# A change to a kernel

A Trainium2 kernel in raw Bass. Each change is traced through the code before it is run; then its result is given, and at the end why.

## The inputs

From the reference program:

~~~python
kernel_name = 'mk_cond_resid_d4_seqx_r4_aca9e0'
~~~

The reference program's inputs, by name, type and shape:

~~~text
x: float32 [64, 64, 512]
itok_B_1_198: int32 [64]
itok_B_0_7: int32 [64]
fside_8xS_0: float32 [8, 64]
L0_cond_weights: float32 [200, 64, 64]
L1_cond_weights: float32 [8, 64, 64]
L2_cond_weights: float32 [8, 64, 64]
L3_cond_Wg: float32 [512, 2048]
L3_cond_Wu: float32 [512, 2048]
L3_cond_Wd: float32 [2048, 512]
L3_cond_Ag: float32 [8, 512, 16]
L3_cond_Bg: float32 [8, 16, 2048]
L3_cond_Au: float32 [8, 512, 16]
L3_cond_Bu: float32 [8, 16, 2048]
L3_cond_Ad: float32 [8, 2048, 16]
L3_cond_Bd: float32 [8, 16, 512]
~~~

## The kernel

This version passes the check below. Parts that the changes do not touch are left out, as marked.

~~~python
from contextlib import ExitStack
import concourse.bass as bass
from concourse import mybir
F32 = mybir.dt.float32
F32R = mybir.dt.float32r
I32 = mybir.dt.int32
U32 = mybir.dt.uint32
ALU = mybir.AluOpType
ACT = mybir.ActivationFunctionType
P = 128
SAMPLES, C, T = 64, 64, 512
ADAPTERS, RANK = 8, 16
HIDDEN = 2048
KC = T // P
BLOCKS = HIDDEN // P
PAIRS = SAMPLES // 2
QUARTERS = 4
QP = PAIRS // QUARTERS
TP = QP // 2
TOK = TP * P
SUPER = BLOCKS // 2
UNITS = BLOCKS + 1
A11, S1, A12, S2, A22_T3, S3, A22 = range(7)
S4 = A22_T3
KH = 2 * TOK
WH = 2 * P
DOWN_COLS = T + P
# ... lines 28 to 30 left out
TURNS_FROM = 5
WARM_UP = (10, 14, 10)
SUBJECTS = 200
# ... lines 34 to 40 stand in the diff
    with ExitStack() as ctx:
        def sb(name, shape, dt=F32):
            return ctx.enter_context(nc.sbuf_tensor(name, shape, dt))
        def bank(name):
            return ctx.enter_context(nc.psum_tensor(name, [P, 512], F32))
        def sem(name):
            return ctx.enter_context(nc.semaphore(name))
        xo_hi = sb("xo_hi", [P, 7, KH], F32R)
        xo_lo = sb("xo_lo", [P, 7, KH], F32R)
        acc = sb("acc", [P, 2, QP, T])
        u = sb("u", [P, 2, 2 * TOK], F32R)
        vacc = sb("vacc", [P, 2, TOK])
# ... lines 53 to 55 left out
        wd_raw = sb("wd_raw", [P, 2, DOWN_COLS])
# ... lines 57 to 59 left out
        g0 = sb("g0", [P, TOK])
        g1 = sb("g1", [P, TOK])
        up0 = sb("up0", [P, TOK])
        up1 = sb("up1", [P, TOK])
# ... lines 64 to 66 left out
        st_lo = sb("st_lo", [P, 7, WH])
        st_a21 = sb("st_a21", [P, WH])
# ... lines 69 to 75 left out
        pattern = sb("pattern", [P, 2, 4 * RANK])
        sel = sb("sel", [P, TP, 2, 2, 4 * RANK], F32R)
        ints = sb("ints", [P, 2, SAMPLES], I32)
        adf = sb("adf", [P, SAMPLES])
        pair_ad = sb("pair_ad", [P, PAIRS])
# ... lines 81 to 88 stand in the diff
        r_int = sb("r_int", [P, RANK], I32)
        r_int2 = sb("r_int2", [P, RANK], I32)
        idx_w = sb("idx_w", [P, PAIRS, 2], I32)
        idx_b = sb("idx_b", [P, PAIRS], I32)
        table = sb("table", [P, 8])
        px = bank("px")
        py = bank("py")
        pz = bank("pz")
        pd = [bank(f"pd{i}") for i in range(4)]
        pv = bank("pv")
        def four(ap):
            return ap.rearrange("p (j n) -> p j n", j=TP)
# ... lines 101 to 104 left out
        ea_four = [four(acc[:, 1, t, :]) for t in range(2)]
        eb_four = [four(acc[:, 1, 2 + t, :]) for t in range(2)]
        f_four = [four(acc[:, 1, 4 + t, :]) for t in range(2)]
# ... lines 108 to 116 stand in the diff
        layer_banks = pd + [px, py, pv, pz]
        turn_banks = [py, pv, py, pv]
        ints_in = sem("ints_in")
        bias_in = sem("bias_in")
        e0_in = sem("e0_in")
# ... lines 122 to 124 left out
        e_out = sem("e_out")
        oe_in = [sem(f"oe_in{i}") for i in range(2)]
# ... lines 127 to 131 left out
        bias_done = sem("bias_done")
        b_hi_done = sem("b_hi_done")
        b_lo_done = sem("b_lo_done")
# ... lines 135 to 146 stand in the diff
        o_a1_done = sem("o_a1_done")
        o_a2_kept = sem("o_a2_kept")
        o_s1_sum = sem("o_s1_sum")
        o_s2_sum = sem("o_s2_sum")
        o_s3_sum = sem("o_s3_sum")
        o_s4_sum = sem("o_s4_sum")
        o_hi = [sem(f"o_hi{k}") for k in range(7)]
        o_done = [sem(f"o_done{k}") for k in range(7)]
# ... lines 155 to 174 left out
        w_done = [sem(f"w_done{g}") for g in range(4)]
# ... lines 176 to 187 left out
        s1_kept = sem("s1_kept")
# ... lines 189 to 201 left out
        down_add = sem("down_add")
        ua_hi_done = sem("ua_hi_done")
        ua_done = sem("ua_done")
        sel_done = sem("sel_done")
        sel_mm = sem("sel_mm")
# ... lines 207 to 267 left out
        def _(sp):
            def load_x(q, t):
                src = x[16 * q + 8 * t:16 * q + 8 * t + 8].rearrange("(q s) c t -> (s c) q t", s=2)
                sp.dma_start(acc[:, q % 2, TP * t:TP * (t + 1), :], src).then_inc(x_in[q % 2][t], 16)
            def load_weights(n):
# ... lines 273 to 278 stand in the diff
                sp.dma_start(wd_raw[:, n % 2, :], w_dn[n % BLOCKS]).then_inc(dn_in[n % 2], 16)
            def load_b(k):
                slots, cols = piece(k)
                for before in range(k):
                    if set(range(7)[piece(before)[0]]) & set(range(7)[slots]):
                        sp.wait_ge(b_out[before], piece_out(before))
                sp.dma_start(st_lo[:, slots, :].rearrange("p g n -> p (g n)"), b_rows[:, cols]
                             ).then_inc(b_in[k], 16)
# ... lines 287 to 300 left out
            def store_last_pairs():
                q = QUARTERS - 1
                for p in range(TP, QP):
                    first = 2 * (QP * q + p)
                    sp.wait_ge(y_add, q * QP + p + 1)
                    sp.dma_start(out[first:first + 2].rearrange("s c t -> (s c) t"), acc[:, q % 2, p, :]
                                 ).then_inc(y_out[q % 2][1], 16)
            def store_y(q, t):
                first = 16 * q + 8 * t
# ... lines 310 to 329 stand in the diff
            store_b(0)
            load_b(1)
            sp.wait_ge(o_done[S4], 1)
            load_down(0)
            load_down(1)
            for q, b in units():
# ... lines 336 to 357 left out
                if (q, b) == (0, BDN_AT - 1):
                    for half in range(2):
                        sp.wait_ge(xops_out[half], TP * 64)
                    sp.dma_start(st_lo[:, 0:2, :].rearrange("p k n -> p (k n)"), bd_rows).then_inc(bdn_in, 16)
# ... lines 362 to 364 left out
                if b == BLOCKS - 1 and q + 1 < QUARTERS:
                    for half in range(2):
# ... lines 367 to 381 stand in the diff
                for half in range(2):
                    sp.wait_ge(y_out[half][t], (1 + TP if t and half == (QUARTERS - 1) % 2 else 2) * 16)
            for k in range(PIECES):
                sp.wait_ge(b_out[k], piece_out(k))
            sp.wait_ge(e_out, 2 * 16)
        @block.gpsimd
        def _(gp):
            chain = [0]
            def link(ins):
                chain[0] += 1
                ins.then_inc(pool_step, 1)
                gp.wait_ge(pool_step, chain[0])
            def gather_rows(dst, rows_of, rows, semaphore):
                gp.indirect_dma_start(out=dst, out_offset=None, in_=rows_of,
                                      in_offset=bass.IndirectOffsetOnAxis(ap=rows.bitcast(U32), axis=0)
                                      ).then_inc(semaphore, 16)
# ... lines 398 to 408 left out
            def low(dst, src_raw, src_hi):
                return gp.tensor_tensor(dst, src_raw, src_hi, ALU.subtract)
            gp.iota(p_int[:, 0:1], [[0, 1]], base=0, channel_multiplier=1).then_inc(consts, 1)
            gp.iota(r_int[:, :], [[1, RANK]], base=P, channel_multiplier=-1).then_inc(consts, 1)
            link(gp.memset(ident[:, :], 0.0))
            gp.affine_select(out=ident[:, :], in_=ident[:, :], compare_op=ALU.not_equal, fill=1.0, base=0,
                             pattern=[[-1, P]], channel_multiplier=1).then_inc(consts, 1)
            gp.wait_ge(idx_done, 1)
# ... lines 417 to 433 stand in the diff
                low(part(st_lo[:, slots, :]), st_lo[:, slots, :], part(st_hi[:, slots, :])).then_inc(b_lo_done, 1)
            def down_low(n):
                gp.wait_ge(dn_hi_done, n + 1)
                low(wd_lo[:, n % 2, :], wd_raw[:, n % 2, :], wd_hi[:, n % 2, :]).then_inc(dn_done, 1)
            def h_low(q, b, t):
                gp.wait_ge(h_hi_done[t], blocks_done(q, b))
                low(h_lo[:, t, b % 2, :], (g1 if t else g0)[:, :], h_hi[:, t, b % 2, :]).then_inc(h_lo_done[t], 1)
# ... lines 441 to 475 left out
        def _(act):
            def copy(dst, src):
                return act.activation(dst, src, ACT.Copy)
            def weights_high(n, g):
                lo, hi = GROUPS[g]
                act.wait_ge(t_done, 4 * n + (1, 3, 2, 4)[g])
                src = w_raw[:, :, g, :] if g < 3 else w_raw[:, 1:2, 3, :]
                copy(wg_hi[:, lo:hi, :], src).then_inc(w_hi_done[g], 1)
            def down_high(n):
                act.wait_ge(dn_in[n % 2], (n // 2 + 1) * 16)
                copy(wd_hi[:, n % 2, :], wd_raw[:, n % 2, :]).then_inc(dn_hi_done, 1)
            def b_high(k):
                slots, _ = piece(k)
                act.wait_ge(b_in[k], 16)
                copy(part(st_hi[:, slots, :]), st_lo[:, slots, :]).then_inc(b_hi_done, 1)
            def add_bias(dst, psum, pair):
# ... lines 492 to 522 stand in the diff
                    act.wait_ge(bdown_mm, q * QP + TP * t)
                copy(v_parts(q, t)[0], vacc[:, t, :]).then_inc(v_hi_done, 1)
            def ua_high(q, t, m):
                src = ((g0, up0), (g1, up1))[t][m]
                if q:
                    act.wait_ge(down_mm, 5 * (phase(q - 1, SUPER - 1, t) + 1))
# ... lines 529 to 537 left out
            for q, b in units():
                n = unit(q, b)
                last = n + 1 == QUARTERS * UNITS
# ... lines 541 to 558 left out
                copy(g0[:, :], px[:, :]).then_inc(s1_kept, 1)
                act.wait_ge(p5_mm, n + 1)
                if b == 0:
                    act.wait_ge(ua_done, 4 * q + 4)
# ... lines 563 to 574 stand in the diff
                    if turns(q, j) > 1:
                        for half in range(2):
# ... lines 577 to 648 left out
        def _(dve):
            chain = [0]
            def link(ins):
                chain[0] += 1
                ins.then_inc(dve_step, 1)
                dve.wait_ge(dve_step, chain[0])
            def gather_numbers():
# ... lines 656 to 660 left out
                for s in range(2):
                    rows = slice(s * C, (s + 1) * C)
# ... lines 663 to 666 left out
                dve.tensor_scalar(idx_w[:, :, 0], pair_su[:, :], float(C), p_f[:, 5:6], ALU.mult, ALU.add)
                dve.tensor_scalar(idx_w[:, :, 1], pair_ad[:, :], float(C), p_f[:, 6:7], ALU.mult, ALU.add
                                  ).then_inc(idx_done, 1)
            def block_numbers():
# ... lines 671 to 695 stand in the diff
                    for term in (part, part + 2):
                        dve.tensor_scalar(pattern[:, part, term * RANK:(term + 1) * RANK], r_int2[:, :],
                                          0.0, None, ALU.is_equal)
                link(dve.tensor_scalar(onehot[:, :], adf[:, :], p_f[:, 0:1], None, ALU.is_equal))
            def sums(n):
                raw_w, to = (lambda g: w_raw[:, 0, g, :]), (lambda g: w_raw[:, 1, g, :])
                dve.wait_ge(raw_in, (n + 1) * 16)
                dve.tensor_tensor(to(0), raw_w(3), raw_w(0), ALU.subtract).then_inc(t_done, 1)
                dve.tensor_tensor(to(2), raw_w(2), raw_w(3), ALU.subtract).then_inc(t_done, 1)
                dve.wait_ge(t_done, 4 * n + 1)
                dve.tensor_tensor(to(1), raw_w(2), to(0), ALU.subtract).then_inc(t_done, 1)
                dve.wait_ge(t_done, 4 * n + 3)
                dve.tensor_tensor(to(3), raw_w(1), to(1), ALU.subtract).then_inc(t_done, 1)
            def weights_low(n, g):
                lo, hi = GROUPS[g]
                src = w_raw[:, :, g, :] if g < 3 else w_raw[:, 1:2, 3, :]
                dve.wait_ge(w_hi_done[g], n + 1)
                dve.tensor_tensor(wg_lo[:, lo:hi, :], src, wg_hi[:, lo:hi, :], ALU.subtract).then_inc(w_done[g], 1)
            def b_low(k):
                slots, _ = piece(k)
# ... lines 716 to 732 stand in the diff
            dve.tensor_scalar(p_int[:, 2:3], p0, 63, None, ALU.bitwise_and)
            link(dve.tensor_scalar(p_int[:, 5:6], p0, 6, None, ALU.logical_shift_right))
# ... lines 735 to 757 stand in the diff
                    xo_lo[:, A11:A12 + 1:2, :].rearrange("p k (c n) -> p k c n", c=2)[:, :, :, j * P:(j + 1) * P],
                    pd[j][:, :].rearrange("p (k c n) -> p k c n", k=2, c=2),
# ... lines 760 to 799 stand in the diff
                dve.wait_ge(turn_kept, g)
                dve.tensor_tensor(a(S1), st_a21[:, :], a(A22), ALU.add).then_inc(s1_summed, 1)
                dve.tensor_tensor(a(S3), a(A11), st_a21[:, :], ALU.subtract)
                dve.wait_ge(s1_summed, g)
                dve.tensor_tensor(a(S2), a(S1), a(A11), ALU.subtract).then_inc(s2_summed, 1)
                dve.wait_ge(s2_summed, g)
                dve.tensor_tensor(a(S4), a(A12), a(S2), ALU.subtract).then_inc(turn_summed, 1)
# ... lines 807 to 810 left out
            def add_down(q, m, t):
                d = phase(q, m, t)
                for r, j in enumerate(order(d)):
                    dve.wait_ge(down_mm, 5 * d + r + 1)
                    if j == 4:
                        if m == 0:
                            ins = dve.tensor_copy(vacc[:, t, :], pv[:, :])
                        else:
                            ins = dve.tensor_tensor(vacc[:, t, :], pv[:, :], vacc[:, t, :], ALU.add)
                    else:
                        dst = acc[:, q % 2, TP * t + j, :]
                        ins = dve.tensor_tensor(dst, pd[j][:, :], dst, ALU.add)
# ... lines 823 to 825 left out
            def v_mask(q, t):
                first = 2 * (q * QP + TP * t)
                dve.wait_ge(down_add, added(phase(q, SUPER - 1, t), 4))
                v3 = vacc[:, t, :].rearrange("p (s c) -> p s c", c=C)
                dve.tensor_tensor(
                    v3, v3, onehot[:, first:first + 2 * TP].unsqueeze(2).to_broadcast([P, 2 * TP, C]),
                    ALU.mult).then_inc(v_masked, 1)
            def v_low(q, t):
# ... lines 834 to 841 stand in the diff
            def ua_low(q, t, m, nth):
# ... lines 843 to 858 stand in the diff
                    dve.tensor_tensor(
                        u[:, m, t * TOK:(t + 1) * TOK].rearrange("p (j s c) -> p j s c", j=TP, s=2),
# ... lines 861 to 871 stand in the diff
                if b == -1 and q:
# ... lines 873 to 879 stand in the diff
                    e = made(q, i)
                    dve.wait_ge(e_mm, e)
                    if e > 1:
                        dve.wait_ge(layer_mm, e - 1)
# ... lines 884 to 890 stand in the diff
                    token_low(q, parts_at(q, b))
                dve.wait_ge(p7_mm, n + 1)
                dve.wait_ge(s5_kept, n + 1)
                dve.tensor_tensor(up1[:, :], px[:, :], up1[:, :], ALU.add).then_inc(u3_done, 1)
# ... lines 895 to 900 left out
                if b >= 0:
# ... lines 902 to 906 left out
                    dve.tensor_tensor(up1[:, :], pz[:, :], up1[:, :], ALU.add).then_inc(c22_done, 1)
# ... lines 908 to 911 left out
                    dve.tensor_tensor(g1[:, :], g1[:, :], up1[:, :], ALU.mult).then_inc(h_done[1], 1)
                    if not last:
# ... lines 914 to 926 stand in the diff
                    if last:
                        v_low(q, phase_at[2])
                if b == BLOCKS - 1 and q + 1 < QUARTERS:
# ... lines 930 to 935 left out
        def _(pe):
# ... lines 937 to 955 left out
            def warm_up(count):
                for _ in range(count):
                    pe.matmul(px[:, 0:P], ident[:, :], ident[:, :], start=True, stop=True)
            def turn(par, t, j, psum):
                for c in range(KC):
                    ins = pe.transpose(psum[:, c * P:(c + 1) * P], acc[:, par, TP * t + j, c * P:(c + 1) * P],
                                       ident[:, :])
                return ins
# ... lines 964 to 996 left out
            def select(q, t):
                pe.wait_ge(ua_done, 4 * q + 2 * (t + 1))
                for j in range(TP):
                    pe.wait_ge(sel_done, q * QP + TP * t + j + 1)
                    for m, psum in enumerate(((py, pz), (pd[0], pd[1]))[t]):
                        for part, ua in enumerate((h_hi, h_lo)):
                            ins = pe.matmul(psum[:, j * P:(j + 1) * P],
                                            sel[:, j, part].rearrange("p s e -> p (s e)"),
                                            ua[:, t, m, j * P:(j + 1) * P], start=(part == 0), stop=(part == 1))
                    ins.then_inc(sel_mm, 1)
            def finish(q, t):
                pe.wait_ge(v_done, 2 * q + t + 1)
                vs = v_parts(q, t)
                for j in range(TP):
                    cols = slice(j * P, (j + 1) * P)
                    if t and q + 1 < QUARTERS:
                        pe.wait_ge(y_add, q * QP + j + 1)
                    elif t:
                        pe.wait_ge(down_add, added(phase(q, SUPER - 1, 1), j))
                    elif q + 1 == QUARTERS and j == TP - 1:
                        pe.wait_ge(y_add, q * QP + 1)
                    for i, (vp, w) in enumerate(((vs[0], bdn_hi), (vs[0], bdn_lo), (vs[1], bdn_hi))):
                        ins = pe.matmul(finish_bank(q, t, j)[:, :], vp[:, cols], w[:, :], start=(i == 0), stop=(i == 2))
                    ins.then_inc(bdown_mm, 1)
            pe.wait_ge(consts, 3)
            warm_up(WARM_UP[0])
            pe.wait_ge(e0_in, 2 * 16)
            pe.wait_ge(e2_done, 1)
# ... lines 1025 to 1062 stand in the diff
            for q, b in units():
                n = unit(q, b)
                i = pair_at(q, b)
                j = turn_at(q, b)
                adapters = b == -1
                first = n == 0
                pe.wait_ge(w_done[0], n + 1)
# ... lines 1070 to 1083 stand in the diff
                    pe.wait_ge(u_done, 4 * q + 1)
                elif n:
                    pe.wait_ge(c12_done, n)
                else:
                    pe.wait_ge(o_a2_kept, TP)
# ... lines 1089 to 1132 left out
                if b == 0:
                    if q:
                        pe.wait_ge(y_add, (q - 1) * QP + TP)
                    select(q, 1)
                pe.wait_ge(s5_kept, n + 1)
                if adapters:
                    tokens_ready(q, S4)
                ins = product(py, S4, False, True)
# ... lines 1141 to 1149 stand in the diff
                    pe.wait_ge(u_done, 4 * q + 4)
                    lora(pz, b, 1, 1, start=True).then_inc(lora22_mm, 1)
                pe.wait_ge(w_done[3], n + 1)
                pe.wait_ge(u3_done, n + 1)
                if adapters:
                    tokens_ready(q, A22)
                ins = product(px, A22, False, True)
                if not adapters:
# ... lines 1158 to 1163 stand in the diff
                if b == 0 and q:
                    pe.wait_ge(u_done, 4 * q + 4)
                    finish(q - 1, 1)
# ... lines 1167 to 1174 left out
def kernel(x, itok_B_1_198, itok_B_0_7, fside_8xS_0, L0_cond_weights, L1_cond_weights, L2_cond_weights,
# ... lines 1176 to 1180 left out
    def a(v):
        return np.asarray(v)
# ... lines 1183 to 1191 left out
    def adapters_out(w):
        return a(w).reshape(P, BLOCKS, 1, P)
    def in_half(w, s):
        rows = np.zeros((w.shape[0], C, 2, C), w.dtype)
# ... lines 1196 to 1211 stand in the diff
            [a(L3_cond_Wd).reshape(BLOCKS, P, T),
             a(L3_cond_Ad).reshape(ADAPTERS, BLOCKS, P, RANK).transpose(1, 2, 0, 3).reshape(BLOCKS, P, P)], axis=2),
        "b_rows": np.concatenate([adapters_out(L3_cond_Bg), adapters_out(L3_cond_Bu)], axis=2).reshape(P, -1),
        "bd_rows": a(L3_cond_Bd).reshape(P, T),
    }
    arrays = {name: np.ascontiguousarray(v) for name, v in arrays.items()}
    nc = bacc.Bacc("TRN2", target_bir_lowering=False, num_devices=1)
    t = {name: nc.dram_tensor(name, v.shape, mybir.dt.from_np(v.dtype), kind="ExternalInput").ap()
# ... lines 1220 to 1225 stand in the diff
~~~

## The check

Each version is built for the chip and then run in the instruction-level simulator with its race detector on. The run must end, and the outputs must be finite and agree with the reference within bounds. A version can fail by a data race, a semaphore race, a deadlock, NaN or inf, wrong values, a read of memory that it has not written, or a refusal by the build. The simulator fills memory that was never written with NaN and refuses most reads of bytes that still belong to an earlier tile. The race detector takes semaphore waits and drains, with what follows from them, as order. Queue order serves between TensorE's matmuls and transposes, except in the row-tile case below; on another engine it does not order a compute instruction's write after an earlier compute instruction's read, whatever the distance. It also counts as data races, when nothing orders them, two engines on one PSUM bank and 32-partition quadrant, reads included; two matmuls from different row tiles of one tiling mode into one bank and quadrant; and two Pool instructions in which different Q7 cores both read or both write the same 16 partitions, the cores being counted from each operand's start partition. A wait on an engine's compute instruction covers its earlier compute instructions. Most reads of SBUF or PSUM bytes last written under another tensor's name are refused, padding included.

## Change 1, to the kernel above

~~~diff
--- before.py
+++ after.py
@@ -34,7 +34,7 @@
 BW = 4 * P
 PIECES = SUPER - 1
 BDN_AT = 14
-def cond_resid_kernel(nc, x, subject, adapter, w0_rows, w1_pairs, w2_rows, bias_t, w_gu, w_dn, b_rows, bd_rows, out):
+def cond_resid_kernel(nc, x, subject, adapter, w0_rows, w1_pairs, w2_rows, bias_pairs, w_gu, w_dn, b_rows, bd_rows, out):
     b_table = [nc.dram_tensor(f"b_table{m}", (2 * P, BW), F32).ap() for m in range(SUPER)]
     e_table = nc.dram_tensor("e_table", (2 * ADAPTERS * C, P), F32).ap()
     xops = nc.dram_tensor("xops", (2, 7, P, KH), F32).ap()
@@ -81,8 +81,6 @@
         pair_su = sb("pair_su", [P, PAIRS])
         onehot = sb("onehot", [P, SAMPLES])
         bias = sb("bias", [P, PAIRS])
-        bias_n = sb("bias_n", [P, PAIRS])
-        bias_src = sb("bias_src", [P, ADAPTERS])
         p_int = sb("p_int", [P, 8], I32)
         p_f = sb("p_f", [P, 8])
         half_mask = sb("half_mask", [P, 2])
@@ -108,9 +106,16 @@
         w1_four = four(acc[:, 1, 6, :])
         w2_four = four(acc[:, 1, 7, 0:TP * C])
         e2_four = four(acc[:, 1, 7, TP * C:2 * TP * C])
-        es_four = vacc[:, :, :].rearrange("p a n -> p (a n)")[:, 0:3 * TP * C].rearrange("p (j n) -> p j n", j=TP)
-        eye_two = up1[:, 0:C]
-        a2_raw = [acc[:, 1, i, :] for i in (0, 1, 6, 7)]
+        vacc_all = vacc[:, :, :].rearrange("p a n -> p (a n)")
+        es_four = four(vacc_all[:, 0:3 * TP * C])
+        bias_src = vacc_all[:, 3 * TP * C:3 * TP * C + P]
+        eye_two = st_a21[:, 0:C]
+        eq_first = four(st_a21[:, C:2 * C])
+        eq_row = st_a21[:, 2 * C:2 * C + PAIRS]
+        pick = [a[:, :].rearrange("p (j n) -> p j n", j=TP) for a in (g0, g1, up0, up1)] \
+            + [four(wd_raw[:, i, 0:T]) for i in range(2)] \
+            + [four(st_lo[:, 4:6, :].rearrange("p k n -> p (k n)")), four(g0[:, :])]
+        a2_raw = [acc[:, 1, i:i + 2, :].rearrange("p a n -> p (a n)") for i in (0, 6)]
         s_raw = {S1: acc[:, 1, 2:4, :].rearrange("p a n -> p (a n)"), S2: acc[:, 1, 4:6, :].rearrange("p a n -> p (a n)"),
                  S3: vacc[:, :, :].rearrange("p a n -> p (a n)"),
                  S4: wd_raw[:, :, :].rearrange("p a n -> p (a n)")[:, 0:KH]}
@@ -135,12 +140,16 @@
         bdn_hi_done = sem("bdn_hi_done")
         bdn_done = sem("bdn_done")
         e2_done = sem("e2_done")
+        eq_done = sem("eq_done")
+        bias_mm = sem("bias_mm")
+        pick_made = sem("pick_made")
+        pick_mm = sem("pick_mm")
+        eb_done = sem("eb_done")
         oe_mm = sem("oe_mm")
         oe_add = sem("oe_add")
         of_mm = sem("of_mm")
         of_add = sem("of_add")
         o_layer_mm = sem("o_layer_mm")
-        o_layer_v = sem("o_layer_v")
         o_layer_a = sem("o_layer_a")
         o_turn = sem("o_turn")
         o_a1_hi = sem("o_a1_hi")
@@ -273,6 +282,10 @@
                 b = n % UNITS - 1
                 sp.dma_start(w_raw[:, 0, :, :].rearrange("p g n -> p (g n)"), w_gu[b if b >= 0 else BLOCKS]
                              ).then_inc(raw_in, 16)
+            def next_weights(n):
+                for g in range(4):
+                    sp.wait_ge(w_done[g], n + 2)
+                load_weights(n + 2)
             def load_down(n):
                 if n >= 2:
                     sp.wait_ge(dn_done, n - 1)
@@ -310,20 +323,19 @@
                 sp.wait_ge(y_add, q * QP + TP * (t + 1))
                 sp.dma_start(out[first:first + 8].rearrange("(q s) c t -> (s c) q t", s=2),
                              acc[:, q % 2, TP * t:TP * (t + 1), :]).then_inc(y_out[q % 2][t], 16)
-            sp.dma_start(w1_four, w1_pairs.rearrange("j p n -> p j n")).then_inc(e0_in, 16)
-            sp.dma_start(w2_four, w2_rows.rearrange("(j p) n -> p j n", p=P)).then_inc(e0_in, 16)
             sp.dma_start(ints[:, 0, :], subject.partition_broadcast(P)).then_inc(ints_in, 16)
             sp.dma_start(ints[:, 1, :], adapter.partition_broadcast(P)).then_inc(ints_in, 16)
+            sp.dma_start(w2_four, w2_rows.rearrange("p (j n) -> p j n", j=TP)).then_inc(e0_in, 16)
+            sp.dma_start(w1_four, w1_pairs.rearrange("p (j n) -> p j n", j=TP)).then_inc(e0_in, 16)
+            sp.dma_start(bias_src, bias_pairs).then_inc(bias_in, 16)
             load_x(0, 0)
             load_weights(0)
-            for s in range(2):
-                sp.dma_start(bias_src[s * C:(s + 1) * C, :], bias_t).then_inc(bias_in, 16)
+            load_x(0, 1)
+            load_b(0)
             sp.wait_ge(oe_add, 1)
             for s in range(2):
                 sp.dma_start(e_table[s * ADAPTERS * C:(s + 1) * ADAPTERS * C].rearrange("(j p) n -> p j n", p=P),
                              es_four[:, :, (1 - s) * C:(1 - s) * C + P]).then_inc(e_out, 16)
-            load_x(0, 1)
-            load_b(0)
             for g in range(4):
                 sp.wait_ge(w_done[g], 1)
             load_weights(1)
@@ -367,15 +379,15 @@
                         sp.wait_ge(xops_out[half], TP * (q + 1) * 64)
                     for done, k in ((p1_mm, A11), (p5_mm, S1), (p6_mm, S2), (p2_mm, A12), (p7_mm, S3), (p3_mm, S4),
                                     (p4_mm, A22)):
+                        if k == A22:
+                            next_weights(n)
                         sp.wait_ge(done, n + 1)
                         for g, xo in enumerate((xo_hi, xo_lo)):
                             sp.dma_start(raw(xo[:, k, :]), xops[g, k]).then_inc(xop_in[k], 16)
                     load_down(blocks_done(q, b))
                     load_down(blocks_done(q, b) + 1)
-                if n + 2 < QUARTERS * UNITS:
-                    for g in range(4):
-                        sp.wait_ge(w_done[g], n + 2)
-                    load_weights(n + 2)
+                elif n + 2 < QUARTERS * UNITS:
+                    next_weights(n)
             store_y(QUARTERS - 1, 0)
             store_last_pairs()
             for t in range(2):
@@ -417,17 +429,11 @@
             for t in range(2):
                 for j in range(TP):
                     gather_rows(ea_four[t][:, j, :], w0_rows, idx_w[:, TP * t + j, 0:1], oe_in[t])
-                if t == 0:
-                    gp.wait_ge(e_out, 2 * 16)
-                for j in range(TP):
-                    gather_rows(eb_four[t][:, j, :], e_table, idx_w[:, TP * t + j, 1:2], oe_in[t])
-            for k in (S2, S4):
-                gp.wait_ge(o_hi[k], 1)
-                low(xo_lo[:, k, :], s_raw[k], xo_hi[:, k, :]).then_inc(o_done[k], 1)
             gp.wait_ge(idx_b_done, 1)
             gp.wait_ge(b_out[0], piece_out(0))
             for t in range(2):
                 gather_b(0, 0, t)
+            gp.wait_ge(e_out, 2 * 16)
             def b_low(k):
                 slots, _ = piece(k)
                 gp.wait_ge(b_hi_done, k + 1)
@@ -492,31 +498,28 @@
                 return act.activation(dst, psum, ACT.Identity, bias=bias[:, pair:pair + 1])
             act.wait_ge(consts, 3)
             act.activation(table[:, :], ident[:, 0:8], ACT.Silu)
+            act.wait_ge(bias_mm, 1)
+            copy(bias[:, :], py[:, 0:PAIRS]).then_inc(bias_done, 1)
             for g in (0, 2, 1, 3):
                 weights_high(0, g)
+            b_high(0)
             act.wait_ge(bias_done, 1)
-            for p in (1, 3):
-                act.wait_ge(o_layer_mm, p + 1)
-                add_bias(acc[:, 0, p, :], layer_banks[p][:, :], p).then_inc(o_layer_a, 1)
-            for j in range(TP):
-                act.wait_ge(o_turn, j + 1)
-                copy(xo_hi[:, A11:A12 + 1:2, :].rearrange("p k (c n) -> p k c n", c=2)[:, :, :, j * P:(j + 1) * P],
-                     pd[j][:, :].rearrange("p (k c n) -> p k c n", k=2, c=2)).then_inc(o_a1_hi, 1)
-            b_high(0)
-            for p in (5, 7):
-                act.wait_ge(o_layer_mm, p + 1)
-                add_bias(acc[:, 0, p, :], layer_banks[p][:, :], p).then_inc(o_layer_a, 1)
-            for j in range(TP):
-                act.wait_ge(o_turn, TP + j + 1)
-                copy(a2_raw[j], turn_banks[j][:, :]).then_inc(o_a2_kept, 1)
+            for t in range(2):
+                for p in range(TP * t, TP * (t + 1)):
+                    act.wait_ge(o_layer_mm, p + 1)
+                    add_bias(acc[:, 0, p, :], layer_banks[p][:, :], p).then_inc(o_layer_a, 1)
+                for j in range(TP):
+                    act.wait_ge(o_turn, TP * t + j + 1)
+                    if t == 0:
+                        copy(xo_hi[:, A11:A12 + 1:2, :].rearrange("p k (c n) -> p k c n", c=2)[:, :, :, j * P:(j + 1) * P],
+                             pd[j][:, :].rearrange("p (k c n) -> p k c n", k=2, c=2)).then_inc(o_a1_hi, 1)
+                    else:
+                        copy(acc[:, 1, :, j * P:(j + 1) * P].rearrange("p (k c) n -> p k c n", c=2)[:, 0:4:3],
+                             turn_banks[j][:, :].rearrange("p (k c n) -> p k c n", k=2, c=2)).then_inc(o_a2_kept, 1)
             for k, summed in ((S1, o_s1_sum), (S2, o_s2_sum), (S3, o_s3_sum), (S4, o_s4_sum)):
-                act.wait_ge(summed, TP)
+                act.wait_ge(summed, 2 if k == S1 else TP)
                 copy(xo_hi[:, k, :], s_raw[k]).then_inc(o_hi[k], 1)
-            act.wait_ge(o_a2_kept, TP)
-            for j in range(TP):
-                ins = copy(xo_hi[:, A22, :].rearrange("p (c n) -> p c n", c=2)[:, :, j * P:(j + 1) * P],
-                           a2_raw[j][:, WH:2 * WH].rearrange("p (c n) -> p c n", c=2))
-            ins.then_inc(o_hi[A22], 1)
+            copy(xo_hi[:, A22, :], a2_raw[1]).then_inc(o_hi[A22], 1)
             def v_high(q, t):
                 act.wait_ge(v_masked, 2 * q + t + 1)
                 if q + 1 < QUARTERS:
@@ -563,12 +566,14 @@
                 elif n:
                     act.wait_ge(h_done[1], blocks_done(q, b - 1))
                 copy(up1[:, :], py[:, :]).then_inc(s5_kept, 1)
-                if not last:
+                if not last and b > 0:
                     weights_high(n + 1, 0)
                 act.wait_ge(p6_mm, n + 1)
                 if b != 0 and n:
                     act.wait_ge(h_done[0], blocks_done(q, b - 1))
                 copy(up0[:, :], px[:, :]).then_inc(s2_kept, 1)
+                if not last and b <= 0:
+                    weights_high(n + 1, 0)
                 j = turn_at(q, b)
                 if j is not None:
                     act.wait_ge(turn_mm, turns(q, j))
@@ -671,25 +676,23 @@
                 dve.tensor_scalar(p_int[:, 1:2], p0, 4, None, ALU.logical_shift_right)
                 dve.tensor_scalar(p_int[:, 3:4], p0, 5, 1, ALU.logical_shift_right, ALU.bitwise_and)
                 dve.tensor_scalar(r_int2[:, :], r_int[:, :], 15, None, ALU.bitwise_and)
-                dve.tensor_copy(adf[:, :], ints[:, 1, :])
                 link(dve.tensor_scalar(p_int[:, 4:5], p0, 15, None, ALU.bitwise_and))
                 dve.tensor_copy(p_f[:, 0:1], p_int[:, 1:2])
                 link(dve.tensor_scalar(p_f[:, 2:3], p_int[:, 3:4], float(P), None, ALU.mult))
                 link(dve.tensor_tensor(p_f[:, 3:4], p_f[:, 2:3], p_int[:, 4:5], ALU.add))
                 dve.tensor_scalar(idx_b[:, :], pair_ad[:, :], float(RANK), p_f[:, 3:4], ALU.mult, ALU.add
                                   ).then_inc(idx_b_done, 1)
-            def bias_table():
-                dve.wait_ge(bias_in, 2 * 16)
-                for a in range(ADAPTERS):
-                    ins = dve.tensor_scalar((bias_n if a else bias)[:, :], pair_ad[:, :], float(a),
-                                            bias_src[:, a:a + 1], ALU.is_equal, ALU.mult)
-                    link(ins)
-                    if a:
-                        ins = dve.tensor_tensor(bias[:, :], bias[:, :], bias_n[:, :], ALU.add)
-                        if a + 1 < ADAPTERS:
-                            link(ins)
-                ins.then_inc(bias_done, 1)
-                dve.wait_ge(bias_done, 1)
+            def picks(p):
+                dve.tensor_tensor(
+                    pick[p].rearrange("p j (s c) -> p j s c", s=2),
+                    eq_first[:, :, 2 * p:2 * p + 2].unsqueeze(3).to_broadcast([P, TP, 2, C]),
+                    eye_two.unsqueeze(1).unsqueeze(1).to_broadcast([P, TP, 2, C]), ALU.mult).then_inc(pick_made, 1)
+            def picked(t):
+                dve.wait_ge(pick_mm, t + 1)
+                dve.tensor_tensor(
+                    eb_four[t].rearrange("p j (s d) -> p j s d", s=2),
+                    four((pz, px)[t][:, 0:TP * C]).unsqueeze(2).to_broadcast([P, TP, 2, C]),
+                    half_mask[:, :].unsqueeze(1).unsqueeze(3).to_broadcast([P, TP, 2, C]), ALU.mult).then_inc(eb_done, 1)
             def tables():
                 link(dve.memset(pattern[:, :, :], 0.0))
                 for part in range(2):
@@ -716,17 +719,26 @@
                 dve.wait_ge(b_hi_done, k + 1)
                 dve.tensor_tensor(part(st_lo[:, slots, :]), st_lo[:, slots, :], part(st_hi[:, slots, :]), ALU.subtract
                                   ).then_inc(b_lo_done, 1)
-            def o_layer(p):
-                dve.wait_ge(o_layer_mm, p + 1)
-                dve.tensor_scalar(acc[:, 0, p, :], layer_banks[p][:, :], bias[:, p:p + 1], None, ALU.add
-                                  ).then_inc(o_layer_v, 1)
             def o_combine(t):
                 dve.wait_ge(of_mm, t + 1)
-                dve.tensor_tensor(f_four[t], four((pv, pz)[t][:, :]), eb_four[t], ALU.add).then_inc(of_add, 1)
-            def of_pair(k, j):
-                return s_raw[k].rearrange("p (c n) -> p c n", c=2)[:, :, j * P:(j + 1) * P]
+                dve.tensor_tensor(f_four[t], four((pv, py)[t][:, :]), eb_four[t], ALU.add).then_inc(of_add, 1)
+            def of_pair(ap, j):
+                return ap.rearrange("p (c n) -> p c n", c=2)[:, :, j * P:(j + 1) * P]
+            def o_low(k, src):
+                dve.wait_ge(o_hi[k], 1)
+                dve.tensor_tensor(xo_lo[:, k, :], src, xo_hi[:, k, :], ALU.subtract).then_inc(o_done[k], 1)
             def chunks(ap):
                 return ap.rearrange("p (c n) -> p c n", c=2)
+            def selectors(q, t):
+                for j in range(TP):
+                    p = q * QP + TP * t + j
+                    if p >= TP:
+                        dve.wait_ge(sel_mm, p - TP + 1)
+                    dve.tensor_tensor(
+                        sel[:, j],
+                        pattern[:, :, :].unsqueeze(2).to_broadcast([P, 2, 2, 4 * RANK]),
+                        onehot[:, 2 * p:2 * p + 2].unsqueeze(1).unsqueeze(3).to_broadcast([P, 2, 2, 4 * RANK]),
+                        ALU.mult).then_inc(sel_done, 1)
             dve.memset(es_four, 0.0)
             dve.wait_ge(consts, 2)
             p0 = p_int[:, 0:1]
@@ -735,23 +747,38 @@
             link(dve.tensor_copy(half_mask[:, 1:2], p_int[:, 5:6]))
             link(dve.tensor_scalar(half_mask[:, 0:1], half_mask[:, 1:2], -1.0, 1.0, ALU.mult, ALU.add))
             gather_numbers()
+            dve.tensor_copy(adf[:, :], ints[:, 1, :])
             dve.wait_ge(consts, 3)
             link(dve.tensor_tensor(eye_two, ident[:, 0:C], ident[:, C:2 * C], ALU.add))
             dve.wait_ge(e0_in, 2 * 16)
             dve.tensor_tensor(e2_four, w2_four, eye_two.unsqueeze(1).to_broadcast([P, TP, C]), ALU.add
                               ).then_inc(e2_done, 1)
+            dve.tensor_scalar(eq_row, pair_ad[:, :], p_f[:, 1:2], None, ALU.is_equal).then_inc(eq_done, 1)
+            for j in range(TP):
+                ins = dve.tensor_scalar(eq_first[:, j, :], adf[:, 0:2 * QP], p_f[:, 4:5], float(2 * j),
+                                        ALU.subtract, ALU.is_equal)
+            link(ins)
+            for p in range(TP):
+                picks(p)
             dve.wait_ge(e2_done, 1)
             dve.wait_ge(oe_mm, 1)
             dve.tensor_tensor(es_four[:, :, C:2 * C], four(pv[:, 0:TP * C]), e2_four, ALU.add).then_inc(oe_add, 1)
+            for p in range(TP, QP - 1):
+                picks(p)
+            picked(0)
+            picks(QP - 1)
+            sums(0)
+            dve.wait_ge(eb_done, 1)
+            o_combine(0)
+            picked(1)
             block_numbers()
-            sums(0)
-            bias_table()
             for g in (0, 2, 1, 3):
                 weights_low(0, g)
+            dve.wait_ge(eb_done, 2)
+            o_combine(1)
+            b_low(0)
             tables()
-            o_combine(0)
-            for p in (0, 2):
-                o_layer(p)
+            selectors(0, 0)
             for j in range(TP):
                 dve.wait_ge(o_a1_hi, j + 1)
                 ins = dve.tensor_tensor(
@@ -760,40 +787,27 @@
                     xo_hi[:, A11:A12 + 1:2, :].rearrange("p k (c n) -> p k c n", c=2)[:, :, :, j * P:(j + 1) * P],
                     ALU.subtract)
             ins.then_inc(o_a1_done, 1)
-            b_low(0)
-            o_combine(1)
-            for p in (4, 6):
-                o_layer(p)
+            for i in range(2):
+                both = [a.rearrange("p (c n) -> p c n", c=2)[:, :, 2 * i * P:2 * (i + 1) * P] for a in (s_raw[S1], *a2_raw)]
+                dve.wait_ge(o_a2_kept, 2 * (i + 1))
+                dve.tensor_tensor(both[0], both[1], both[2], ALU.add).then_inc(o_s1_sum, 1)
+            dve.wait_ge(o_s1_sum, 2)
             for j in range(TP):
-                dve.wait_ge(o_a2_kept, j + 1)
-                dve.tensor_tensor(of_pair(S1, j), chunks(a2_raw[j][:, 0:WH]), chunks(a2_raw[j][:, WH:2 * WH]), ALU.add
-                                  ).then_inc(o_s1_sum, 1)
+                dve.tensor_tensor(of_pair(s_raw[S2], j), of_pair(s_raw[S1], j), chunks(pd[j][:, 0:WH]), ALU.subtract
+                                  ).then_inc(o_s2_sum, 1)
+            o_low(S1, s_raw[S1])
+            dve.wait_ge(e_out, 2 * 16)
             for j in range(TP):
-                dve.wait_ge(o_s1_sum, j + 1)
-                dve.tensor_tensor(of_pair(S2, j), of_pair(S1, j), chunks(pd[j][:, 0:WH]), ALU.subtract
-                                  ).then_inc(o_s2_sum, 1)
+                dve.tensor_tensor(of_pair(s_raw[S3], j), chunks(pd[j][:, 0:WH]), of_pair(a2_raw[0], j), ALU.subtract
+                                  ).then_inc(o_s3_sum, 1)
+            o_low(S2, s_raw[S2])
             dve.wait_ge(o_s2_sum, TP)
             for j in range(TP):
-                dve.tensor_tensor(of_pair(S4, j), chunks(pd[j][:, WH:2 * WH]), of_pair(S2, j), ALU.subtract
+                dve.tensor_tensor(of_pair(s_raw[S4], j), chunks(pd[j][:, WH:2 * WH]), of_pair(s_raw[S2], j), ALU.subtract
                                   ).then_inc(o_s4_sum, 1)
-            for k in (S1,):
-                dve.wait_ge(o_hi[k], 1)
-                dve.tensor_tensor(xo_lo[:, k, :], s_raw[k], xo_hi[:, k, :], ALU.subtract
-                                  ).then_inc(o_done[k], 1)
-            for j in range(TP):
-                dve.tensor_tensor(of_pair(S3, j), chunks(pd[j][:, 0:WH]), chunks(a2_raw[j][:, 0:WH]), ALU.subtract
-                                  ).then_inc(o_s3_sum, 1)
-            dve.wait_ge(o_s3_sum, TP)
-            dve.wait_ge(o_hi[S3], 1)
-            dve.tensor_tensor(xo_lo[:, S3, :], s_raw[S3], xo_hi[:, S3, :], ALU.subtract
-                              ).then_inc(o_done[S3], 1)
-            dve.wait_ge(o_hi[A22], 1)
-            for j in range(TP):
-                ins = dve.tensor_tensor(xo_lo[:, A22, :].rearrange("p (c n) -> p c n", c=2)[:, :, j * P:(j + 1) * P],
-                                        chunks(a2_raw[j][:, WH:2 * WH]),
-                                        xo_hi[:, A22, :].rearrange("p (c n) -> p c n", c=2)[:, :, j * P:(j + 1) * P],
-                                        ALU.subtract)
-            ins.then_inc(o_done[A22], 1)
+            o_low(S3, s_raw[S3])
+            o_low(S4, s_raw[S4])
+            o_low(A22, a2_raw[1])
             def token_sums(q, j):
                 a = lambda k: st_lo[:, k, :]
                 g = turns(q, j)
@@ -834,8 +848,8 @@
                 dve.wait_ge(v_hi_done, 2 * q + t + 1)
                 hi, lo = v_parts(q, t)
                 dve.tensor_tensor(lo, vacc[:, t, :], hi, ALU.subtract).then_inc(v_done, 1)
-            def finish(q, t):
-                for j in range(TP):
+            def finish(q, t, pairs=range(TP)):
+                for j in pairs:
                     dve.wait_ge(bdown_mm, q * QP + TP * t + j + 1)
                     dst = acc[:, q % 2, TP * t + j, :]
                     dve.tensor_tensor(dst, finish_bank(q, t, j)[:, :], dst, ALU.add).then_inc(y_add, 1)
@@ -843,16 +857,6 @@
                 src = ((g0, up0), (g1, up1))[t][m]
                 dve.wait_ge(ua_hi_done, 4 * q + nth)
                 dve.tensor_tensor(h_lo[:, t, m, :], src[:, :], h_hi[:, t, m, :], ALU.subtract).then_inc(ua_done, 1)
-            def selectors(q, t):
-                for j in range(TP):
-                    p = q * QP + TP * t + j
-                    if p >= TP:
-                        dve.wait_ge(sel_mm, p - TP + 1)
-                    dve.tensor_tensor(
-                        sel[:, j],
-                        pattern[:, :, :].unsqueeze(2).to_broadcast([P, 2, 2, 4 * RANK]),
-                        onehot[:, 2 * p:2 * p + 2].unsqueeze(1).unsqueeze(3).to_broadcast([P, 2, 2, 4 * RANK]),
-                        ALU.mult).then_inc(sel_done, 1)
             def select(q, t):
                 dve.wait_ge(sel_mm, q * QP + TP * (t + 1))
                 for m, psum in enumerate(((py, pz), (pd[0], pd[1]))[t]):
@@ -861,11 +865,10 @@
                         psum[:, :].rearrange("p (j s c) -> p j s c", j=TP, s=2),
                         half_mask[:, :].unsqueeze(1).unsqueeze(3).to_broadcast([P, TP, 2, C]),
                         ALU.mult).then_inc(u_done, 1)
-            selectors(0, 0)
             for q, b in units():
                 n = unit(q, b)
                 last = n + 1 == QUARTERS * UNITS
-                if not last:
+                if not last and b > 0:
                     sums(n + 1)
                 if parts_at(q, b) is not None:
                     token_sums(q, parts_at(q, b))
@@ -873,7 +876,7 @@
                     v_low(q - 1, 0)
                 if b == 0 and q:
                     v_low(q - 1, 1)
-                if not last:
+                if not last and b > 0:
                     weights_low(n + 1, 0)
                 i = pair_at(q, b)
                 if i is not None:
@@ -884,7 +887,11 @@
                     dve.tensor_tensor(f_one[:, :], pd[2][:, 0:P], eb_one[:, i % 2, :], ALU.add
                                       ).then_inc(f_done, 1)
                 dve.wait_ge(p2_mm, n + 1)
+                dve.wait_ge(s1_kept, n + 1)
                 dve.tensor_tensor(g0[:, :], pz[:, :], g0[:, :], ALU.add).then_inc(c11_done, 1)
+                if not last and b <= 0:
+                    sums(n + 1)
+                    weights_low(n + 1, 0)
                 if not last:
                     weights_low(n + 1, 1)
                 if parts_at(q, b) is not None:
@@ -914,13 +921,15 @@
                         weights_low(n + 1, 3)
                 else:
                     ua_low(q, 0, 1, 2)
-                    if q:
-                        finish(q - 1, 0)
                     ua_low(q, 1, 1, 3)
-                    select(q, 0)
-                    ua_low(q, 1, 0, 4)
                     weights_low(n + 1, 2)
                     weights_low(n + 1, 3)
+                    ua_low(q, 1, 0, 4)
+                    if q:
+                        finish(q - 1, 0, range(0, 2))
+                    select(q, 0)
+                    if q:
+                        finish(q - 1, 0, range(2, TP))
                     selectors(q, 1)
                 for phase_at in down_phases(q, b):
                     add_down(*phase_at)
@@ -1025,38 +1034,43 @@
             for j in range(TP):
                 ins = pe.matmul(pv[:, j * C:(j + 1) * C], w1_four[:, j, :], e2_four[:, j, :], start=True, stop=True)
             ins.then_inc(oe_mm, 1)
-            for t in range(2):
-                warm_up(WARM_UP[1 + t])
-                pe.wait_ge(oe_in[t], 2 * TP * 16)
-                if t == 0:
-                    pe.wait_ge(oe_add, 1)
+            pe.wait_ge(bias_in, 16)
+            pe.wait_ge(eq_done, 1)
+            pe.matmul(py[:, 0:PAIRS], bias_src, eq_row, start=True, stop=True).then_inc(bias_mm, 1)
+            warm_up(WARM_UP[1])
+            pe.wait_ge(oe_add, 1)
+            for p in range(QP):
+                pe.wait_ge(pick_made, p + 1)
                 for j in range(TP):
-                    ins = pe.matmul((pv, pz)[t][:, j * P:(j + 1) * P], ea_four[t][:, j, :], eb_four[t][:, j, :],
+                    ins = pe.matmul((pz, px)[p // TP][:, p % TP * C:(p % TP + 1) * C], pick[p][:, j, :], es_four[:, j, C:2 * C],
+                                    start=(j == 0), stop=(j == TP - 1))
+                if p % TP == TP - 1:
+                    ins.then_inc(pick_mm, 1)
+            def o_combine(t):
+                pe.wait_ge(oe_in[t], TP * 16)
+                pe.wait_ge(eb_done, t + 1)
+                for j in range(TP):
+                    ins = pe.matmul((pv, py)[t][:, j * P:(j + 1) * P], ea_four[t][:, j, :], eb_four[t][:, j, :],
                                     start=True, stop=True)
                 ins.then_inc(of_mm, 1)
+            def o_layers(t):
                 pe.wait_ge(x_in[0][t], 16)
                 pe.wait_ge(of_add, t + 1)
                 for j in range(TP):
                     p = TP * t + j
                     pe.matmul(layer_banks[p][:, :], f_four[t][:, j, :], acc[:, 0, p, :], start=True, stop=True
                               ).then_inc(o_layer_mm, 1)
-                if t == 0:
-                    for j in range(TP):
-                        if j % 2:
-                            pe.wait_ge(o_layer_a, j // 2 + 1)
-                        else:
-                            pe.wait_ge(o_layer_v, j // 2 + 1)
-                        turn(0, 0, j, pd[j]).then_inc(o_turn, 1)
+            pe.wait_ge(bias_done, 1)
+            o_combine(0)
+            o_layers(0)
+            o_combine(1)
+            for j in range(TP):
+                pe.wait_ge(o_layer_a, j + 1)
+                turn(0, 0, j, pd[j]).then_inc(o_turn, 1)
+            pe.wait_ge(eb_done, 2)
+            o_layers(1)
             def first_turn(j):
-                p = TP + j
-                if p % 2:
-                    pe.wait_ge(o_layer_a, p // 2 + 1)
-                else:
-                    pe.wait_ge(o_layer_v, p // 2 + 1)
-                if j == 0:
-                    pe.wait_ge(o_layer_a, 3)
-                if j == 1:
-                    pe.wait_ge(o_layer_v, 4)
+                pe.wait_ge(o_layer_a, (6, 7, 7, 8)[j])
                 if j >= 2:
                     pe.wait_ge(o_a2_kept, j - 1)
                 turn(0, 1, j, turn_banks[j]).then_inc(o_turn, 1)
@@ -1070,14 +1084,14 @@
                 if n:
                     pe.wait_ge(c21_kept, n)
                 else:
-                    pe.wait_ge(o_layer_v, 3)
+                    pe.wait_ge(o_layer_a, TP + 1)
                 if adapters:
                     tokens_ready(q, A11)
                 product(px, A11, True, True).then_inc(p1_mm, 1)
                 if first:
                     for a in range(TP):
                         first_turn(a)
-                    pe.wait_ge(o_layer_a, 4)
+                    pe.wait_ge(o_layer_a, QP)
                     pe.wait_ge(w_done[1], 1)
                     product(pz, A12, True, True).then_inc(p2_mm, 1)
                 if b == 0:
@@ -1141,9 +1155,6 @@
                 if not adapters:
                     ins = lora(py, b, 1, 0)
                 ins.then_inc(p3_mm, 1)
-                if adapters and q:
-                    pe.wait_ge(down_add, 5 * q * 2 * SUPER)
-                    finish(q - 1, 0)
                 if not adapters:
                     pe.wait_ge(c11_done, n + 1)
                     pe.wait_ge(b_got_in[1], (q * SUPER + b // 2 + 1) * TP * 16)
@@ -1158,6 +1169,9 @@
                     ins = lora(px, b, 0, 1)
                 ins.then_inc(p4_mm, 1)
                 if adapters:
+                    if q:
+                        pe.wait_ge(down_add, 5 * q * 2 * SUPER)
+                        finish(q - 1, 0)
                     pe.wait_ge(c11_done, n + 1)
                     pe.wait_ge(c12_done, n + 1)
                     select(q, 0)
@@ -1196,16 +1210,21 @@
         rows[:, :, s, :] = w.transpose(0, 2, 1)
         return rows.reshape(-1, P)
     def in_pairs(w):
-        return np.stack([in_half(w, 0).reshape(-1, C, P)[0::2], in_half(w, 1).reshape(-1, C, P)[1::2]],
-                        axis=1).reshape(-1, P, P)
+        both = np.stack([in_half(w, 0).reshape(-1, C, P)[0::2], in_half(w, 1).reshape(-1, C, P)[1::2]], axis=1)
+        return both.reshape(-1, P, P).transpose(1, 0, 2).reshape(P, -1)
+    def by_adapter(w):
+        rows = np.zeros((2, C, 2, C), w.dtype)
+        for s in range(2):
+            rows[s, :ADAPTERS, s, :] = w
+        return rows.reshape(P, P)
     arrays = {
         "x": a(x),
         "subject": a(itok_B_1_198),
         "adapter": a(itok_B_0_7),
         "w0_rows": np.concatenate([in_half(a(L0_cond_weights), s) for s in range(2)], axis=0),
         "w1_pairs": in_pairs(a(L1_cond_weights)),
-        "w2_rows": a(L2_cond_weights).reshape(-1, C),
-        "bias_t": a(fside_8xS_0).T,
+        "w2_rows": a(L2_cond_weights).reshape(-1, P, C).transpose(1, 0, 2).reshape(P, -1),
+        "bias_pairs": by_adapter(a(fside_8xS_0)),
         "w_gu": np.concatenate([gate_up(by_block(L3_cond_Wg), by_block(L3_cond_Wu)),
                                 gate_up(adapters_in(L3_cond_Ag), adapters_in(L3_cond_Au))], axis=0),
         "w_dn": np.concatenate(
@@ -1220,6 +1239,6 @@
          for name, v in arrays.items()}
     out = nc.dram_tensor("out", (SAMPLES, C, T), F32, kind="ExternalOutput").ap()
     cond_resid_kernel(nc, t["x"], t["subject"], t["adapter"], t["w0_rows"], t["w1_pairs"], t["w2_rows"],
-                      t["bias_t"], t["w_gu"], t["w_dn"], t["b_rows"], t["bd_rows"], out)
+                      t["bias_pairs"], t["w_gu"], t["w_dn"], t["b_rows"], t["bd_rows"], out)
     r = run_bass_kernel_spmd(nc, [arrays], core_ids=[0])
     return r.results[0]["out"]
~~~

### Trace

1. The diff, hunk by hunk.
   - The input `bias_t` becomes `bias_pairs`, and `bias_n` and the old `bias_src` tensor go.
   - `bias_src` becomes a view of `vacc`, as `es_four` already is. `eye_two`, `eq_first` and `eq_row` become views of `st_a21`. `pick` holds eight views over `g0/g1/up0/up1`, `wd_raw`, `st_lo` slots 4:6, and `g0` again. `a2_raw` becomes two KH-wide views.
   - New semaphores are `eq_done`, `bias_mm`, `pick_made`, `pick_mm`, `eb_done`. `o_layer_v` goes.
   - SP: the load order changes, and `next_weights` moves ahead of A22's reload.
   - Pool: the e-table gathers for `eb_four` go, and so do its S2/S4 lows.
   - ACT: it copies the bias from `py`, does all eight layer copies, and makes `weights_high(n+1,0)` later for b <= 0.
   - DVE: `picks`, `picked` and `o_low` are added, the sums are reordered, and `finish` is split.
   - PE: bias and pick matmuls are added, and `finish(q-1,0)` moves after p4. Host arrays are re-laid.

2. Extents. `vacc` has 1024 columns: `es_four` takes 0:768 and `bias_src` 768:896. `st_a21` has 256: eye 0:64, `eq_first` 64:128 as 4 x 16, `eq_row` 128:160. Each `pick` is 512 columns read as [4,128]. `wd_raw[:, i, 0:T]` fits in 640, and two `st_lo` slots make 512. All are in bounds, and SBUF use shrinks.

3. Are the bias values right? `by_adapter` puts w[a] at row 64s+a, columns 64s+c. `eq_row` compares `pair_ad` with `p_f[:, 1:2]`. The matmul sums over K, so partition 64s+c receives w[adapter of that half's sample][c] if `p_f[:,1]` is p mod 64. The lines writing `p_f` columns 1 and 4 are left out, in `gather_numbers`. `p_int[:,2]` = p&63 and `p_int[:,5]` = p>>6 are visibly prepared for such columns. Nothing printed contradicts it.

4. Pick values: `pick[p][k,j,(s,c)]` is (adapter(2p+s) - p_f4 == 2j) * (k mod 64 == c). `es_four[:, j, C:2C]` holds adapter 2j+(k>>6). The four accumulating matmuls give E[adapter][c][:] at partition 64s+c. `picked` multiplies by `half_mask`, placing the block in half s. The stored table has the same form: `(1 - s) * C` gives E|0 for s=0 and 0|E for s=1. The values agree. Each group finishes before the next group's start in that bank, so clearing the bits does no harm; the Trainium skill's page on PSUM warns about open groups.

5. DVE ordering. `adf` is unlinked, but `link(... eye_two ...)` follows and covers it. `link(ins)` after the `eq_first` loop covers all four writes before `picks(0)`. `pick[7]` reuses `g0`: `picked(0)` waits `pick_mm` 1, after PE read `pick[0..3]`. PE waits `pick_made` 8 for p=7, which needs only `pick_mm` 1, given after p=3. No cycle.

6. PSUM banks in the prologue.
   - `py`: the bias matmul, then ACT's copy, then PE waits `bias_done` before `o_combine` writes `py`.
   - `pv`: DVE reads it before `oe_add`, which PE waits for.
   - `pz` picks are read after `pick_mm` 1 while PE fills `px`, another bank. `px` is read after `pick_mm` 2.
   - Layers 4..7 go to px, py, pv, pz after `eb_done` 2 and `of_add` 2, so all readers are done.
   - Layers 0..3 use `pd`, unread before.
   - `first_turn` waits 6,7,7,8: j=0 needs pair 4 and `py` evacuated (pair 5, count 6). j=1 needs `pv` (pair 6, 7). j=2 needs pair 6 and `o_a2_kept` 1. j=3 needs pair 7 and `o_a2_kept` 2. All met.
   - The A11 product in `px` waits count 5, and p2 in `pz` waits 8.

7. Can the prologue deadlock? ACT waits `bias_mm` (PE, after `eq_done`), then `t_done` from `sums(0)`. DVE reaches `sums(0)` after `picks(7)`. PE's `o_combine(0)` needs `eb_done` 1, `bias_done` and four gathers (`TP * 16`, matching the four left). Pool's gathers follow `idx_done`. ACT's `b_high(0)` waits for `load_b(0)`, now issued before `oe_add`. DVE `picked(1)` comes after `o_combine(0)`, which needs `of_mm` 1. PE's `o_combine(1)` needs `eb_done` 2. PE's turns need `o_layer_a` 1..4, ACT does those before waiting `o_turn`. It drains.

8. The a2 layout. `acc[:, 1]` viewed as (k c) with `[:, 0:4:3]` picks k=0,3: slots 0,1 and 6,7. Column c*512+j*128 in `a2_raw[k]` matches `of_pair`. The S1 halves wait `o_a2_kept` 2 and 4. Overwritten contents (`ea_four`, w1, w2, e2) were read by PE before `o_turn` 5, and by DVE before `oe_add`, which PE waited for.

9. Was removing `act.wait_ge(o_a2_kept, TP)` before A22's copy unsafe? ACT would read its own writes. It has waited `o_s1_sum` 2, which DVE gives after `o_a2_kept` 4, so order follows. Closed.

10. S sums. DVE waits `o_s1_sum` 2 before S2. S3 overwrites `vacc` (es and bias_src): DVE waits `e_out` 32 for the table stores, and `pick_mm` 2 covers PE's bias and pick reads. S4 overwrites `wd_raw`, whose picks are read by then. ACT goes S1, S2, S3, S4, A22, and DVE's lows wait in that order, each with its sums already issued. `load_down(0)` waits `o_done[S4]`, after both ACT and DVE have read.

11. S4 now reads `pd` after S3. Could a PE guard on `o_s3_sum` be too weak? The next printed `pd` writer is `select(0,1)`, which waits `ua_done`, a later DVE increment that covers earlier ones. The pair matmuls' guards are left out.

12. `st_lo` slots 4:6 against the earlier `load_b(0)`: `piece` is left out. A load into other slots is harmless. `load_b(1)` follows `store_b(0)`, whose lows come from DVE after `pick_mm` 2 (the wait inside `store_b` is left out). Later ACT writes of `g0`, `up0` and `st_a21` follow PE instructions that had waited `pick_made` 8.

13. Unit loop, b <= 0. DVE does c11, then `sums(n+1)`, then waits `w_hi_done[0]`, which ACT gives after `s2_kept`. ACT needs p5 and p6. Printed PE waits on that path concern prior-unit results (`u_done` 4q+1, `c12_done` n). With the old low no longer ordering s1's copy, `dve.wait_ge(s1_kept, n + 1)` supplies it. `sums(n+1)` rewrites `w_raw` only after the prior unit's lows, which waited for ACT's highs. Middle trip q=1, b=7 keeps the old place.

14. `finish(q-1,0)` on PE follows p4 with no `y_add` wait for q-1 < 3. DVE takes pairs 0,1, then `select(q,0)`, then 2,3. PE issues all four finish groups before select, so `bdown_mm` and `sel_mm` both arrive. Does PE's `select(q,1)` in unit b=0 reuse `pd` safely? It waits `y_add` (q-1)*QP+TP, reached in the preceding DVE unit. DVE's third `ua_low` precedes weights 2 and 3; ACT's order there is left out, but the wait inside `weights_high` is on `t_done`, already given.

15. SP: at b=15, q<3, `next_weights(n)` waits `w_done` n+2, given within unit n on DVE. That needs nothing from A22's reload or the next `load_down`, both for the next quarter. n+2 is in range there, and the last unit skips by the `elif`.

16. Host layout: w1 becomes (128, 4*128) and w2 (128, 4*64), partition-major, matching "p (j n)". `e0_in` 32 still counts two DMAs, and `bias_in` 16 counts one.

17. No fault was met. The riskiest new access is the overwrite of `vacc` by S3 over the E table and bias rows, closed by `dve.wait_ge(e_out, 2 * 16)` together with `pick_mm` 2. Residual risk lies in the left-out `piece`, the `p_f` columns and ACT's loop order. The forecast is a pass.

Verdict before the run: it passes the check (chance of passing: 80 in 100).

### Result

The version passed the check. It also gave the right result on a Trainium2 chip.

## Why change 1 passed

A near version failed with a data race:

~~~text
RaceCondition: Single-core race (core 0)
WRITE(vacc) without proper synchronization with prior op READ(vacc) that updates e_out to 16, but this WRITE only waited on e_out >= 0. The prior op is SDMA packets on HWDGE queue of SP (qSPDynamicHW) engines 0,1,2,3,4,5,6,7,8,9,10,11,12,13,14,15 (#9 on engine 0).
Prior Instruction I-62 :  SP DMACopy wait:S[oe_add]>=1 out=[dt.float32@e_table_set:[[128, 128], [16384, 4], [1, 128]]] in=[dt.float32@vacc_set+64:[[1024, 128], [192, 4], [1, 128]]] queue=qSPDynamicHW mode=Copy oob_is_err=True cce_op=AluOpType.bypass single_packet=False ant_dge_precooked=True  update:S[e_out]+=16
[cut]
~~~

From that version to this one:

~~~diff
--- before.py
+++ after.py
@@ -797,4 +797,5 @@
                                   ).then_inc(o_s2_sum, 1)
             o_low(S1, s_raw[S1])
+            dve.wait_ge(e_out, 2 * 16)
             for j in range(TP):
                 dve.tensor_tensor(of_pair(s_raw[S3], j), chunks(pd[j][:, 0:WH]), of_pair(a2_raw[0], j), ALU.subtract
~~~

The fragile place is the S3 overwrite of `vacc`. `es_four` is a view of `vacc`, and SP's two stores into `e_table` read it asynchronously; `e_out` at 32 shows that both have finished reading.

In the old kernel Pool waited `e_out` 2 * 16 before gathering `eb_four` from the table. PE waited `oe_in` at 2 * TP * 16, and DVE then waited `of_mm`, so S3 came after the stores by that chain.

The change makes `eb_four` on chip with `picks` and `picked`, and `oe_in` now counts only the `ea_four` gathers. Pool's `e_out` wait stands after them and no longer reaches DVE. `dve.wait_ge(e_out, 2 * 16)` before the S3 loop restores the order.

The near version lacks just that line. Its message names SP's DMACopy I-62 reading `vacc_set+64` (the s=0 store, `(1 - s) * C` = 64) against a WRITE(vacc) that waited only on `e_out >= 0`. The writing instruction is cut from the message; it is likely the S3 `tensor_tensor`. The deciding rule, in the Trainium skill's DMA page, is that a DMA's full completion count shows its data movement finished and a partial count does not; in the message the write had waited only on `e_out >= 0`. `pick_mm` 2 separately covers PE's reads of `vacc`.

The trace in hindsight. The forecast was right. Step 10 decided it: it named S3 over `vacc` and the `e_out` 32 wait for the table stores, and step 17 ranked that first. It did not say why the old kernel needed no such DVE wait, the lost Pool, `oe_in`, `of_mm` chain. Steps 3, 11, 12 and 14 rested partly on left-out lines (the `p_f` columns, the pair matmuls' guards, `piece` and `store_b`, ACT's order). The pass settles those doubts for this version.

To carry over. When a change replaces a round trip through DRAM by on-chip work but keeps the store, check whether the removed gathers were what ordered later overwrites of the store's source, and look for a direct wait on the store's full count.
